# A change to a kernel

A Trainium2 kernel in Tile. Each change is traced through the code before it is run; then its result is given, and at the end why.

## The inputs

From the reference program:

~~~python
kernel_name = 'mk_cond_resid_d1_seqx_r2_324d77'
_drawn_inputs = setup_inputs
def setup_inputs(seed: int=0):
    np.random.seed(seed)
    _w = jnp.asarray
    def _rec_inputs():
        import jax
        import jax.numpy as jnp
        _rk = jax.random.key(seed)
        x = 7.22e-05 + 1 * jax.random.normal(jax.random.fold_in(_rk, 1), (16, 512, 1024), jnp.float32)
        _lenS = 512 - jax.random.randint(jax.random.fold_in(_rk, 7), (16,), 0, max(1, 512 // 4) + 1, jnp.int32)
        _lenS2 = 512 - jax.random.randint(jax.random.fold_in(_rk, 8), (16,), 0, max(1, 512 // 4) + 1, jnp.int32)
        cond_2048 = jax.random.bernoulli(jax.random.fold_in(_rk, 11), 0.5063, (16, 1024)).astype(jnp.float32)
        return (x, cond_2048)
    x, cond_2048 = _rec_inputs()
    def _L0_cond_setup():
        import jax, jax.numpy as jnp
        import numpy as np
        NH = 8
        NEG = -1e+30
        key = jax.random.key(seed)
        k1, k2, k3, k4 = jax.random.split(key, 4)
        B, D, T = (4, 512, 1024)
        x = jax.random.normal(k1, (B, D, T), dtype=jnp.float32)
        mask = jax.random.randint(k2, (B, T), 0, 2).astype(jnp.float32)
        lim = float(np.sqrt(6.0 / (D + D)))
        Wq = jax.random.uniform(k3, (D, D), dtype=jnp.float32, minval=-lim, maxval=lim)
        Wo = jax.random.uniform(k4, (D, D), dtype=jnp.float32, minval=-lim, maxval=lim)
        return {'x': x, 'mask': mask, 'Wq': Wq, 'Wo': Wo}
    _L0_cond_all = _L0_cond_setup()
    _L0_cond_in = {k: v for k, v in _L0_cond_all.items() if k in ('Wq', 'Wo')}
    del _L0_cond_all
    return {'x': x, 'cond_2048': cond_2048, 'L0_cond_Wq': _L0_cond_in['Wq'], 'L0_cond_Wo': _L0_cond_in['Wo']}
def setup_inputs(seed=0):
    import zlib
    import numpy as np
    out = dict(_drawn_inputs(seed))
    spreads = {}
    factors = {}
    for name, (base, spread) in spreads.items():
        noise = np.random.default_rng([zlib.crc32(name.encode()), seed]).standard_normal(out[name].shape)
        drawn = base * np.exp(spread * noise) if base else spread * noise
        out[name] = jnp.asarray(drawn.astype(out[name].dtype))
    for name, factor in factors.items():
        out[name] = (out[name] * factor).astype(out[name].dtype)
    return out
~~~

## The kernel

This version passes the check below.

~~~python
from contextlib import ExitStack
import numpy as np
import concourse.bacc as bacc
import concourse.bass as bass
import concourse.tile as tile
from concourse import mybir
from concourse.bass_utils import run_bass_kernel_spmd
from concourse.masks import make_identity
F32 = mybir.dt.float32
AF = mybir.ActivationFunctionType
ALU = mybir.AluOpType
AX = mybir.AxisListType
PS = bass.MemoryType.PSUM
P = 128
D = 512
T = 1024
H = 8
DK = 64
DC = D // P
TB = T // P
SCALE = 0.125
NEG = -1.0e30
def general_batch(tc, pools, consts, b, x, mask, out):
    nc = tc.nc
    big, wrk, small, ps_s, ps_t, ps_o = pools
    ident, wq, wo = consts
    bs = bass.ds(b, 1)
    xt = big.tile([P, TB, D], F32, name="g_xt")
    nc.sync.dma_start(out=xt, in_=x[bs].rearrange("o (j p) d -> p (o j) d", p=P))
    cm = big.tile([P, T], F32, name="g_cm")
    nc.scalar.dma_start(out=cm, in_=mask[bs].broadcast_to([P, T]))
    rm = small.tile([P, TB], F32, name="g_rm")
    with nc.allow_non_contiguous_dma(reason="mask by token"):
        nc.scalar.dma_start(out=rm, in_=mask[bs].rearrange("o (j p) -> p (o j)", p=P))
    neg = big.tile([P, T], F32, name="g_neg")
    nc.vector.tensor_scalar(neg, cm, -1.0, -NEG, ALU.add, ALU.mult)
    xT = big.tile([P, DC, T], F32, name="g_xT")
    for c in range(DC):
        for g in range(2):
            pt = ps_t.tile([P, 4, P], F32, name="g_pt")
            for k in range(4):
                nc.tensor.transpose(pt[:, k, :], xt[:, 4 * g + k, c * P:(c + 1) * P], ident)
            nc.vector.tensor_copy(xT[:, c, g * 512:(g + 1) * 512], pt.rearrange("p k t -> p (k t)"))
    qT = big.tile([P, DC, T], F32, name="g_qT")
    for e in range(DC):
        for g in range(2):
            pq = ps_o.tile([P, 512], F32, name="g_po")
            for c in range(DC):
                nc.tensor.matmul(pq, lhsT=wq[:, c, e * P:(e + 1) * P], rhs=xT[:, c, g * 512:(g + 1) * 512],
                                 start=(c == 0), stop=(c == DC - 1))
            nc.scalar.copy(qT[:, e, g * 512:(g + 1) * 512], pq)
    v = big.tile([P, TB, D], F32, name="g_v")
    for j in range(TB):
        pt = ps_t.tile([P, 4, P], F32, name="g_pt")
        for e in range(DC):
            nc.tensor.transpose(pt[:, e, :], qT[:, e, j * P:(j + 1) * P], ident)
        nc.vector.tensor_copy(v[:, j, :], pt.rearrange("p k t -> p (k t)"))
    for i in range(TB):
        ctx = wrk.tile([P, D], F32, name="g_ctx")
        for h in range(H):
            r0, e = (h % 2) * DK, h // 2
            ps = ps_s.tile([P, T], F32, name="g_ps")
            for g in range(2):
                nc.tensor.matmul(ps[:, g * 512:(g + 1) * 512], lhsT=qT[r0:r0 + DK, e, i * P:(i + 1) * P],
                                 rhs=qT[r0:r0 + DK, e, g * 512:(g + 1) * 512], start=True, stop=True)
            lg = wrk.tile([P, T], F32, name="g_lg")
            nc.vector.scalar_tensor_tensor(lg, ps, SCALE, cm, ALU.mult, ALU.mult)
            nc.vector.tensor_tensor(lg, lg, neg, ALU.add)
            nc.vector.tensor_scalar(lg, lg, rm[:, i:i + 1], None, ALU.mult)
            mx = small.tile([P, 1], F32, name="g_mx")
            nc.vector.tensor_reduce(mx, lg, AX.X, ALU.max)
            nmx = small.tile([P, 1], F32, name="g_nmx")
            nc.vector.tensor_scalar(nmx, mx, -1.0, None, ALU.mult)
            z = small.tile([P, 1], F32, name="g_z")
            p = wrk.tile([P, T], F32, name="g_p")
            nc.scalar.activation(p, lg, AF.Exp, bias=nmx, scale=1.0, accum_out=z)
            rz = small.tile([P, 1], F32, name="g_rz")
            nc.vector.reciprocal(rz, z)
            pT = wrk.tile([P, TB, P], F32, name="g_pT")
            for g in range(2):
                pt = ps_t.tile([P, 4, P], F32, name="g_pt")
                for k in range(4):
                    nc.tensor.transpose(pt[:, k, :], p[:, (4 * g + k) * P:(4 * g + k + 1) * P], ident)
                nc.scalar.copy(pT[:, 4 * g:4 * g + 4, :], pt)
            pc = ps_o.tile([P, DK], F32, name="g_pc")
            for j in range(TB):
                nc.tensor.matmul(pc, lhsT=pT[:, j, :], rhs=v[:, j, h * DK:(h + 1) * DK],
                                 start=(j == 0), stop=(j == TB - 1))
            nc.vector.tensor_scalar(ctx[:, h * DK:(h + 1) * DK], pc, rz, None, ALU.mult)
        cT = wrk.tile([P, 4, P], F32, name="g_cT")
        pt = ps_t.tile([P, 4, P], F32, name="g_pt")
        for e in range(DC):
            nc.tensor.transpose(pt[:, e, :], ctx[:, e * P:(e + 1) * P], ident)
        nc.scalar.copy(cT, pt)
        po = ps_o.tile([P, 512], F32, name="g_po")
        for e in range(DC):
            nc.tensor.matmul(po, lhsT=cT[:, e, :], rhs=wo[:, e, :], start=(e == 0), stop=(e == DC - 1))
        ot = wrk.tile([P, D], F32, name="g_ot")
        nc.vector.tensor_tensor(ot, po, xt[:, i, :], ALU.add)
        nc.sync.dma_start(out=out[bs, i * P:(i + 1) * P, :].rearrange("o p d -> (o p) d"), in_=ot)
def attention_kernel(tc, x, mask, wq_t, wo_t, out):
    nc = tc.nc
    B = x.shape[0]
    with ExitStack() as c:
        k = c.enter_context(tc.tile_pool(name="k", bufs=1))
        big = c.enter_context(tc.tile_pool(name="big", bufs=1))
        wrk = c.enter_context(tc.tile_pool(name="wrk", bufs=2))
        small = c.enter_context(tc.tile_pool(name="small", bufs=4))
        pss = c.enter_context(tc.tile_pool(name="pss", bufs=1, space=PS))
        pst = c.enter_context(tc.tile_pool(name="pst", bufs=2, space=PS))
        pso = c.enter_context(tc.tile_pool(name="pso", bufs=2, space=PS))
        ident = k.tile([P, P], F32, name="ident")
        make_identity(nc, ident)
        wq = k.tile([P, DC, D], F32, name="wq")
        nc.sync.dma_start(out=wq, in_=wq_t.rearrange("(c p) e -> p c e", p=P))
        wo = k.tile([P, DC, D], F32, name="wo")
        nc.sync.dma_start(out=wo, in_=wo_t.rearrange("(c p) e -> p c e", p=P))
        for b in range(B):
            general_batch(tc, (big, wrk, small, pss, pst, pso), (ident, wq, wo), b, x, mask, out)
def kernel(x, cond_2048, L0_cond_Wq, L0_cond_Wo):
    nc = bacc.Bacc("TRN2", target_bir_lowering=False, num_devices=1)
    arrays = {
        "x_in": np.ascontiguousarray(np.transpose(x, (0, 2, 1))),
        "mask_in": np.ascontiguousarray(cond_2048),
        "wq_in": np.ascontiguousarray(np.transpose(L0_cond_Wq)),
        "wo_in": np.ascontiguousarray(np.transpose(L0_cond_Wo)),
    }
    aps = [nc.dram_tensor(n, a.shape, mybir.dt.from_np(a.dtype), kind="ExternalInput").ap() for n, a in arrays.items()]
    out = nc.dram_tensor("y_out", arrays["x_in"].shape, F32, kind="ExternalOutput").ap()
    with tile.TileContext(nc) as tc:
        attention_kernel(tc, *aps, out)
    r = run_bass_kernel_spmd(nc, [arrays], core_ids=[0])
    return np.ascontiguousarray(np.transpose(r.results[0]["y_out"], (0, 2, 1)))
~~~

## The check

Each version is built for the chip and then run in the instruction-level simulator with its race detector on. The run must end, and the outputs must be finite and agree with the reference within bounds. A version can fail by a data race, a semaphore race, a deadlock, NaN or inf, wrong values, a read of memory that it has not written, or a refusal by the build. The simulator fills memory that was never written with NaN and refuses most reads of bytes that still belong to an earlier tile. Tile gives a tile its slot at its first write; tiles of one tag take their slots in the order in which the code first writes them, while other ready work may be reordered; a deadlock over slots is found when the kernel is built.

## Change 1, to the kernel above

~~~diff
--- before.py
+++ after.py
@@ -7,6 +7,9 @@
 from concourse.bass_utils import run_bass_kernel_spmd
 from concourse.masks import make_identity
 F32 = mybir.dt.float32
+F32R = mybir.dt.float32r
+F16 = mybir.dt.float16
+I32 = mybir.dt.int32
 AF = mybir.ActivationFunctionType
 ALU = mybir.AluOpType
 AX = mybir.AxisListType
@@ -16,10 +19,486 @@
 T = 1024
 H = 8
 DK = 64
+NP = H // 2
 DC = D // P
 TB = T // P
 SCALE = 0.125
 NEG = -1.0e30
+C = 544
+CT = C - 512
+CH = C // 2
+CQ = C + 2
+CM = C
+HG = H // 2
+NMIN = 384
+MMAX = 60.0
+class Fast:
+    def __init__(self, ctx, tc, x, x_nat, mask_t, wq_t, wo_t, out):
+        self.tc, self.nc = tc, tc.nc
+        self.x, self.x_nat, self.out = x, x_nat, out
+        self.B = x.shape[0] // T
+        pool = lambda name, bufs, **k: ctx.enter_context(tc.tile_pool(name=name, bufs=bufs, **k))
+        self.const = pool("const", 1)
+        self.one = pool("one", 1)
+        self.ps_s = pool("ps_s", 2, space=PS)
+        self.ps_av = pool("ps_av", 1, space=PS)
+        self.ps_m = pool("ps_m", 2, space=PS)
+        self.st = {}
+        self.setup(mask_t, wq_t, wo_t)
+    def sb(self, shape, dt, tag, bufs=1):
+        return self.one.tile(shape, dt, tag=tag, bufs=bufs, name=tag)
+    def pm(self, shape):
+        return self.ps_m.tile(shape, F32, tag="m", name="pm")
+    def setup(self, mask_t, wq_t, wo_t):
+        nc, const = self.nc, self.const
+        B = self.B
+        NC = B * TB
+        fixed = lambda name, shape, dt=F32: const.tile(shape, dt, name=name)
+        mt = fixed("mt", [P, B, TB])
+        nc.sync.dma_start(out=mt, in_=mask_t)
+        self.ident = fixed("ident", [P, P])
+        make_identity(nc, self.ident)
+        self.ones8 = fixed("ones8", [H, P])
+        nc.vector.memset(self.ones8, 1.0)
+        tri = fixed("tri", [P, P], F16)
+        nc.vector.memset(tri, 1.0)
+        nc.gpsimd.affine_select(out=tri, in_=tri, pattern=[[1, P]], compare_op=ALU.is_gt, fill=0.0,
+                                base=0, channel_multiplier=-1)
+        on16 = fixed("on16", [P, P], F16)
+        nc.vector.memset(on16, 1.0)
+        def iota(name, shape, pattern, base=0, mult=0, dt=F32):
+            t = fixed(name, shape, dt)
+            nc.gpsimd.iota(t, pattern=pattern, base=base, channel_multiplier=mult,
+                           allow_small_or_imprecise_dtypes=True)
+            return t
+        tok = iota("tok", [P, TB], [[P, TB]], 0, 1)
+        kk = iota("kk", [P, TB - 1], [[P, TB - 1]], P, 0)
+        io8 = iota("io8", [P, TB], [[1, TB]], 0, 0)
+        self.io128 = iota("io128", [P, P], [[1, P]], 0, 0, F16)
+        slot4 = iota("slot4", [P, 4], [[P, 4]], 0, 1)
+        self.row = iota("row", [P, C - NMIN], [[1, C - NMIN]], NMIN, 0)
+        self.id4 = fixed("id4", [P, CT])
+        nc.vector.tensor_tensor(self.id4, self.ident[:, 0:CT], self.ident[:, CT:2 * CT], ALU.add)
+        nc.vector.tensor_tensor(self.id4, self.id4, self.ident[:, 2 * CT:3 * CT], ALU.add)
+        nc.vector.tensor_tensor(self.id4, self.id4, self.ident[:, 3 * CT:], ALU.add)
+        quad = fixed("quad", [P, HG])
+        nc.vector.tensor_reduce(quad, self.ident.rearrange("p (r t) -> p r t", r=HG), AX.X, ALU.add)
+        self.qsel = fixed("qsel", [P, HG, DK])
+        nc.vector.tensor_copy(self.qsel, quad.unsqueeze(2).broadcast_to([P, HG, DK]))
+        self.hsel = fixed("hsel", [H, HG, CT])
+        h4 = fixed("h4", [H, HG])
+        nc.vector.tensor_tensor(h4, self.ident[:H, 0:HG], self.ident[:H, HG:H], ALU.add)
+        nc.vector.tensor_copy(self.hsel, h4.unsqueeze(2).broadcast_to([H, HG, CT]))
+        self.dsel = fixed("dsel", [H, H + 2])
+        nc.vector.tensor_copy(self.dsel[:, :H], self.ident[:H, :H])
+        nc.vector.tensor_reduce(self.dsel[:, H:], self.ident[:H, :H].rearrange("h (g r) -> h g r", g=2), AX.X, ALU.add)
+        mb = self.sb([P, B, TB], F32, "v", 6)
+        nc.vector.tensor_scalar(mb, mt, 0.5, None, ALU.is_gt)
+        mh = self.sb([P, B, TB], F16, "v", 6)
+        nc.vector.tensor_copy(mh, mb)
+        pr = self.pm([P, B, TB])
+        nc.tensor.matmul(pr, lhsT=tri, rhs=mh, start=True, stop=False)
+        for s in range(1, TB):
+            nc.tensor.matmul(pr[:, :, s:], lhsT=on16, rhs=mh[:, :, :TB - s], start=False, stop=(s == TB - 1))
+        pn = self.pm([P, B])
+        for j in range(TB):
+            nc.tensor.matmul(pn, lhsT=on16, rhs=mh[:, :, j], start=(j == 0), stop=(j == TB - 1))
+        self.n = fixed("n", [P, B])
+        nc.vector.tensor_copy(self.n, pn)
+        base = self.sb([P, B, TB], F32, "v", 6)
+        nc.vector.tensor_tensor(base, tok.unsqueeze(1).broadcast_to([P, B, TB]), pr, ALU.subtract)
+        nc.vector.tensor_tensor(base, base, self.n.unsqueeze(2).broadcast_to([P, B, TB]), ALU.add)
+        slot = self.sb([P, B, TB], F32, "v", 6)
+        nc.vector.tensor_tensor(slot, pr, base, ALU.subtract)
+        nc.vector.tensor_tensor(slot, slot, mb, ALU.mult)
+        nc.vector.tensor_tensor(slot, slot, base, ALU.add)
+        slf = slot.rearrange("p b j -> p (b j)")
+        ge = self.sb([P, NC, TB - 1], F32, "q")
+        nc.vector.tensor_tensor(ge, slf.unsqueeze(2).broadcast_to([P, NC, TB - 1]),
+                                kk.unsqueeze(1).broadcast_to([P, NC, TB - 1]), ALU.is_ge)
+        hi = self.sb([P, NC], F32, "v", 6)
+        nc.vector.tensor_reduce(hi, ge, AX.X, ALU.add)
+        self.lo = fixed("lo", [P, NC], F16)
+        nc.vector.scalar_tensor_tensor(self.lo, hi, -float(P), slf, ALU.mult, ALU.add)
+        oh = self.sb([P, NC, TB], F32, "xm", 2)
+        nc.vector.tensor_tensor(oh, hi.unsqueeze(2).broadcast_to([P, NC, TB]),
+                                io8.unsqueeze(1).broadcast_to([P, NC, TB]), ALU.is_equal)
+        self.oht = fixed("oht", [P, B, TB, TB], F16)
+        tj = tok.unsqueeze(2).broadcast_to([P, TB, TB])
+        for b in range(B):
+            nc.vector.tensor_tensor(self.oht[:, b], oh[:, b * TB:(b + 1) * TB, :], tj, ALU.mult)
+        self.hit = fixed("hit", [P, B, 4])
+        nc.vector.tensor_tensor(self.hit, slot4.unsqueeze(1).broadcast_to([P, B, 4]),
+                                self.n.unsqueeze(2).broadcast_to([P, B, 4]), ALU.is_lt)
+        tslot = fixed("tslot", [P, 1])
+        junk = self.sb([P, CT], F32, "v", 6)
+        nc.vector.tensor_tensor(junk, self.id4, self.row[:, 512 - NMIN:], ALU.mult)
+        nc.vector.tensor_reduce(tslot, junk, AX.X, ALU.add)
+        self.hit_t = fixed("hit_t", [P, B])
+        nc.vector.tensor_scalar(self.hit_t, self.n, tslot, None, ALU.is_gt)
+        self.npad = fixed("npad", [P, B])
+        nc.vector.tensor_scalar(self.npad, self.n, -1.0, float(C), ALU.mult, ALU.add)
+        self.ok = fixed("ok", [P, B])
+        t1 = fixed("t1", [P, B])
+        nc.vector.tensor_scalar(self.ok, self.n, float(NMIN), None, ALU.is_ge)
+        nc.vector.tensor_scalar(t1, self.n, float(C), None, ALU.is_le)
+        nc.vector.tensor_tensor(self.ok, self.ok, t1, ALU.mult)
+        eq = self.sb([P, B, TB], F32, "v", 6)
+        nc.vector.tensor_tensor(eq, mt, mb, ALU.is_equal)
+        eqs = fixed("eqs", [P, B])
+        nc.vector.tensor_reduce(eqs, eq, AX.X, ALU.add)
+        eqh = fixed("eqh", [P, B], F16)
+        nc.vector.tensor_copy(eqh, eqs)
+        pe = self.pm([P, B])
+        nc.tensor.matmul(pe, lhsT=on16, rhs=eqh, start=True, stop=True)
+        nc.vector.tensor_scalar(t1, pe, float(T), None, ALU.is_equal)
+        nc.vector.tensor_tensor(self.ok, self.ok, t1, ALU.mult)
+        self.w = {}
+        for name, src in (("q", wq_t), ("o", wo_t)):
+            hi = fixed("w" + name + "h", [P, DC, D], F32R)
+            lo = fixed("w" + name + "l", [P, DC, D], F32R)
+            for c in range(DC):
+                raw = self.sb([P, D], F32, "xa", 13)
+                nc.scalar.dma_start(out=raw, in_=src[c * P:(c + 1) * P, :])
+                nc.vector.tensor_copy(hi[:, c, :], raw)
+                nc.vector.tensor_tensor(lo[:, c, :], raw, hi[:, c, :].bitcast(F32), ALU.subtract)
+            self.w[name] = hi, lo
+        self.xh = fixed("xh", [P, DC, CQ], F32R)
+        self.xl = fixed("xl", [P, DC, CQ], F32R)
+        for t in (self.xh, self.xl):
+            nc.gpsimd.memset(t[:, :, CM + 1:].bitcast(F32), 0.0)
+        self.vt = []
+        for k in range(2):
+            t = fixed(f"vt{k}", [P, H, DK])
+            nc.gpsimd.memset(t, 0.0)
+            self.vt.append(t)
+    def index(self, b):
+        nc = self.nc
+        s = self.st[b] = {"xa": [], "xx": [], "v": [], "c": []}
+        ol = self.sb([P, TB, P], F16, "tmp", 2)
+        lo = self.lo[:, b * TB:(b + 1) * TB]
+        nc.vector.tensor_tensor(ol, self.io128.unsqueeze(1).broadcast_to([P, TB, P]),
+                                lo.unsqueeze(2).broadcast_to([P, TB, P]), ALU.is_equal)
+        pi = self.pm([P, TB])
+        for j in range(TB):
+            nc.tensor.matmul(pi, lhsT=ol[:, j, :], rhs=self.oht[:, b, j, :], start=(j == 0), stop=(j == TB - 1))
+        s["idx"] = self.sb([P, TB], I32, "idx", 4)
+        nc.vector.tensor_scalar(s["idx"], pi, float(b * T), None, ALU.add)
+        s["hr"] = self.sb([P, C - NMIN], F32, "hr", 2)
+        nc.vector.tensor_scalar(s["hr"], self.row, self.n[:, b:b + 1], None, ALU.is_lt)
+        s["nh"] = self.sb([P, C - NMIN], F32, "nh", 3)
+        nc.vector.tensor_scalar(s["nh"], self.row, self.n[:, b:b + 1], None, ALU.is_ge)
+    def rows(self, b, j, tile, n=P):
+        s = self.st[b]
+        self.nc.gpsimd.indirect_dma_start(out=tile[:n], out_offset=None, in_=self.x,
+                                          in_offset=bass.IndirectOffsetOnAxis(ap=s["idx"][:n, j:j + 1], axis=0))
+        return tile
+    def gather(self, b, j):
+        if j < 4:
+            self.st[b]["xa"].append(self.rows(b, j, self.sb([P, D], F32, "xa", 13)))
+        else:
+            self.st[b]["xt"] = self.rows(b, 4, self.sb([P, D], F32, "xt", 1), CT)
+    def mean(self, b, c):
+        nc, s = self.nc, self.st[b]
+        if c == 0:
+            s["ms"] = self.sb([P, DC], F32, "ms", 2)
+        t = self.sb([P, T], F32, "xm", 2)
+        nc.sync.dma_start(out=t, in_=self.x_nat[b, c * P:(c + 1) * P, :])
+        nc.scalar.activation(t, t, AF.Copy, scale=1.0 / T, accum_out=s["ms"][:, c:c + 1])
+    def xsplit(self, dst, src):
+        nc = self.nc
+        nc.vector.tensor_copy(self.xh[dst], src)
+        nc.vector.tensor_tensor(self.xl[dst], src, self.xh[dst].bitcast(F32), ALU.subtract)
+    def xt(self, b, c):
+        nc, s = self.nc, self.st[b]
+        if c < DC:
+            pt = self.pm([P, 4, P])
+            for k in range(4):
+                nc.tensor.transpose(pt[:, k, :], s["xa"][k][:, c * P:(c + 1) * P], self.ident)
+            self.xsplit((slice(None), c, slice(0, 512)), pt.rearrange("p k t -> p (k t)"))
+        else:
+            pt = self.pm([P, DC, CT])
+            for k in range(DC):
+                nc.tensor.transpose(pt[:, k, :], s["xt"][:CT, k * P:(k + 1) * P], self.ident[:CT, :CT])
+            self.xsplit((slice(None), slice(None), slice(512, C)), pt)
+            self.xsplit((slice(None), slice(None), CM), s["ms"])
+    def query(self, b, e, g):
+        nc, s = self.nc, self.st[b]
+        if e == 0 and g == 0:
+            s["q"] = self.sb([P, DC, CQ], F32, "q")
+        cols = slice(0, CH) if g == 0 else slice(CH, CQ)
+        pq = self.pm([P, CQ - CH])[:, :cols.stop - cols.start]
+        wh, wl = self.w["q"]
+        k = 0
+        for c in range(DC):
+            for w, xx in ((wh, self.xh), (wh, self.xl), (wl, self.xh)):
+                nc.tensor.matmul(pq, lhsT=w[:, c, e * P:(e + 1) * P], rhs=xx[:, c, cols],
+                                 start=(k == 0), stop=(k == 3 * DC - 1))
+                k += 1
+        nc.scalar.copy(s["q"][:, e, cols], pq)
+    def qsplit(self, b, e):
+        nc, s = self.nc, self.st[b]
+        q = s["q"][:, e, :C]
+        nc.vector.tensor_tensor(q[:, NMIN:], q[:, NMIN:], s["hr"], ALU.mult)
+        hl = self.sb([P, 2, C], F16, "hl", 1)
+        nc.vector.tensor_copy(hl[:, 0, :], q)
+        nc.vector.tensor_tensor(hl[:, 1, :], q, hl[:, 0, :], ALU.subtract)
+        xx = self.sb([P, 4, C], F16, "xx", 5)
+        lo, up = slice(0, DK), slice(DK, P)
+        nc.sync.dma_start(out=xx[lo, 0:2, :], in_=hl[lo, :, :])
+        nc.sync.dma_start(out=xx[up, 0, :], in_=hl[lo, 1, :])
+        nc.sync.dma_start(out=xx[up, 1, :], in_=hl[lo, 0, :])
+        nc.sync.dma_start(out=xx[lo, 2:4, :], in_=hl[up, :, :])
+        nc.sync.dma_start(out=xx[up, 2, :], in_=hl[up, 1, :])
+        nc.sync.dma_start(out=xx[up, 3, :], in_=hl[up, 0, :])
+        s["xx"].append(xx)
+    def squares(self, v, dst):
+        nc = self.nc
+        sq = self.sb([P, H, DK], F32, "tmp", 2)
+        nc.vector.tensor_tensor(sq, v, v, ALU.mult)
+        nc.vector.tensor_reduce(dst, sq, AX.X, ALU.add)
+    def value(self, b, e):
+        nc, s = self.nc, self.st[b]
+        if e == 0:
+            s["sd"] = self.sb([P, DC + 1, H], F32, "sd")
+        pv = self.pm([P, 4, P])
+        if e < DC:
+            for k in range(4):
+                nc.tensor.transpose(pv[:, k, :], s["q"][:, e, k * P:(k + 1) * P], self.ident)
+            v = self.sb([P, 4, P], F32, "v", 6)
+            nc.scalar.copy(v, pv)
+            s["v"].append(v)
+            self.squares(v.rearrange("p k (h d) -> p (k h) d", h=2), s["sd"][:, e, :])
+        else:
+            s["vt"] = self.vt[b % 2]
+            for k in range(DC):
+                nc.tensor.transpose(pv[:CT, k, :], s["q"][:, k, 512:C], self.ident)
+            for h in range(H):
+                r = h % HG * CT
+                src, dst = pv[:CT, h // 2, h % 2 * DK:h % 2 * DK + DK], s["vt"][r:r + CT, h, :]
+                nc.vector.tensor_copy(dst, src) if h % 2 else nc.scalar.copy(dst, src)
+            self.squares(s["vt"], s["sd"][:, DC, :])
+            s["mq"] = self.sb([P, DC], F32, "mq", 3)
+            nc.vector.tensor_copy(s["mq"], s["q"][:, :, CM])
+    def shift(self, b):
+        nc, s = self.nc, self.st[b]
+        sm = self.sb([P, H], F32, "sm", 2)
+        nc.vector.tensor_reduce(sm.rearrange("p (e h) -> p e h", h=2),
+                                s["sd"][:, :DC, :].rearrange("p e (k h) -> p e h k", h=2), AX.X, ALU.max)
+        nc.vector.tensor_tensor(sm, sm, s["sd"][:, DC, :], ALU.max)
+        pt = self.pm([H, P])
+        nc.tensor.transpose(pt, sm, self.ident)
+        m8 = self.sb([H, 1], F32, "m8", 2)
+        nc.vector.tensor_reduce(m8, pt, AX.X, ALU.max)
+        dg = self.sb([H, H + 2], F32, "dg", 2)
+        nc.vector.tensor_scalar(dg, self.dsel, m8, -SCALE, ALU.mult, ALU.mult)
+        pb = self.pm([P, H + 2])
+        nc.tensor.matmul(pb[:, :H], lhsT=self.ones8, rhs=dg[:, :H], start=True, stop=True)
+        nc.tensor.matmul(pb[:, H:], lhsT=self.hsel.rearrange("h r t -> h (r t)"), rhs=dg[:, H:], start=True, stop=True)
+        s["nm"] = self.sb([P, H + 2], F32, "nm", 2)
+        nc.vector.tensor_copy(s["nm"], pb)
+        okm = self.sb([P, H], F32, "okm")
+        nc.vector.tensor_scalar(okm, s["nm"][:, :H], -MMAX, None, ALU.is_ge)
+        ok1 = self.sb([P, 1], F32, "ok1")
+        nc.vector.tensor_reduce(ok1, okm, AX.X, ALU.min)
+        nc.vector.tensor_tensor(self.ok[:, b:b + 1], self.ok[:, b:b + 1], ok1, ALU.mult)
+        s["corr"] = self.sb([P, H + 2], F32, "corr", 3)
+        nc.scalar.activation(s["corr"], s["nm"], AF.Exp)
+        nc.vector.tensor_scalar(s["corr"], s["corr"], self.npad[:, b:b + 1], None, ALU.mult)
+    def before(self, b):
+        L = lambda f, *a: lambda: f(b, *a)
+        u = [(0, L(self.mean, c)) for c in range(DC)]
+        u += [(0.45, L(self.xt, c)) for c in range(DC)] + [(0.2, L(self.xt, DC))]
+        for e in range(DC):
+            u += [(1.37, L(self.query, e, 0)), (1.37, L(self.query, e, 1)), (0, L(self.qsplit, e)), (0.45, L(self.value, e))]
+        return u + [(0.45, L(self.value, DC)), (0.3, L(self.shift))]
+    def scores(self, b, p, i):
+        nc, s = self.nc, self.st[b]
+        if "z" not in s:
+            s["z"] = self.sb([P, H, 4], F32, "z", 2)
+            s["zt"] = self.sb([P, 2], F32, "zt", 2)
+        if i is None:
+            pt = self.ps_s.tile([P, 2, 512], F32, tag="s", name="pss")
+            for a in range(2):
+                for g in range(2):
+                    for r in range(HG):
+                        xx, k = s["xx"][2 * p + r // 2], r % 2
+                        nc.tensor.matmul(pt[r * CT:(r + 1) * CT, g, :CH], lhsT=xx[:, 2 * k, 512:C],
+                                         rhs=xx[:, 2 * k + a, g * CH:(g + 1) * CH], start=(a == 0), stop=(a == 1))
+            t = self.sb([P, C], F32, "pt", 2)
+            nc.scalar.activation(t.rearrange("p (g c) -> p g c", g=2), pt[:, :, :CH], AF.Exp,
+                                 bias=s["nm"][:, H + p:H + p + 1], scale=SCALE, accum_out=s["zt"][:, p:p + 1])
+            s["pt"] = s.get("pt", []) + [t]
+            return None
+        res = []
+        xx = s["xx"][p]
+        for k in range(2):
+            h = 2 * p + k
+            pt = self.ps_s.tile([P, 2, 512], F32, tag="s", name="pss")
+            for a in range(2):
+                for g in range(2):
+                    nc.tensor.matmul(pt[:, g, :CH], lhsT=xx[:, 2 * k, i * P:(i + 1) * P],
+                                     rhs=xx[:, 2 * k + a, g * CH:(g + 1) * CH], start=(a == 0), stop=(a == 1))
+            t = self.sb([P, C], F32, "p", 4)
+            nc.scalar.activation(t.rearrange("p (g c) -> p g c", g=2), pt[:, :, :CH], AF.Exp,
+                                 bias=s["nm"][:, h:h + 1], scale=SCALE, accum_out=s["z"][:, h, i:i + 1])
+            res.append(t)
+        return res
+    def attend(self, b, p, i, ps):
+        nc, s = self.nc, self.st[b]
+        if i == 0:
+            s["pav"] = self.ps_av.tile([P, 2, 512], F32, tag="av", name="pav")
+        for g in range(2):
+            for k in range(2):
+                if i < 4:
+                    v, e = s["v"][p][:, i, k * DK:(k + 1) * DK], ps[k]
+                else:
+                    v, e = s["vt"][:, 2 * p + k, :], s["pt"][p // 2]
+                nc.tensor.matmul(s["pav"][k * DK:(k + 1) * DK, g, :CH], lhsT=v, rhs=e[:, g * CH:(g + 1) * CH],
+                                 start=(i == 0), stop=(i == 4))
+        if i == 4:
+            c = self.sb([P, C], F32, "c", 4)
+            nc.scalar.copy(c.rearrange("p (g c) -> p g c", g=2), s["pav"][:, :, :CH])
+            s["c"].append(c)
+    def recip(self, b, p):
+        nc, s = self.nc, self.st[b]
+        hs = slice(2 * p, 2 * p + 2)
+        r = self.sb([P, 2, 4], F32, "r", 2)
+        nc.vector.tensor_tensor(r, s["z"][:, hs, :], s["corr"][:, hs].unsqueeze(2).broadcast_to([P, 2, 4]), ALU.subtract)
+        nc.vector.tensor_scalar(r, r, 1e-35, None, ALU.max)
+        nc.vector.reciprocal(r, r)
+        nc.vector.tensor_tensor(r, r, self.hit[:, b, :].unsqueeze(1).broadcast_to([P, 2, 4]), ALU.mult)
+        s["rx"] = self.sb([P, 4, 2, DK], F32, "rx", 2)
+        nc.vector.tensor_copy(s["rx"], r.rearrange("p h k -> p k h").unsqueeze(3).broadcast_to([P, 4, 2, DK]))
+    def norm(self, b, p):
+        nc, s = self.nc, self.st[b]
+        if p == 0:
+            s["ch"] = self.sb([P, NP, 512], F32R, "ch")
+            s["cl"] = self.sb([P, NP, 512], F32R, "cl")
+        pt = self.pm([P, 4, P])
+        for i in range(4):
+            nc.tensor.transpose(pt[:, i, :], s["rx"][:, i, :, :].rearrange("p h d -> p (h d)"), self.ident)
+        c = s["c"][p][:, :512]
+        nc.vector.tensor_tensor(c, c, pt.rearrange("p k t -> p (k t)"), ALU.mult)
+        nc.vector.scalar_tensor_tensor(c[:, NMIN:], s["nh"][:, :512 - NMIN], s["mq"][:, p:p + 1], c[:, NMIN:], ALU.mult, ALU.add)
+        nc.vector.tensor_copy(s["ch"][:, p, :], c)
+        nc.vector.tensor_tensor(s["cl"][:, p, :], c, s["ch"][:, p, :].bitcast(F32), ALU.subtract)
+    def recip_tail(self, b):
+        nc, s = self.nc, self.st[b]
+        r = self.sb([P, 2], F32, "rt", 2)
+        nc.vector.tensor_tensor(r, s["zt"], s["corr"][:, H:], ALU.subtract)
+        nc.vector.tensor_scalar(r, r, 1e-35, None, ALU.max)
+        nc.vector.reciprocal(r, r)
+        nc.vector.tensor_scalar(r, r, self.hit_t[:, b:b + 1], None, ALU.mult)
+        s["rxt"] = self.sb([P, 2, HG, DK], F32, "rxt")
+        for g in range(2):
+            nc.vector.tensor_scalar(s["rxt"][:, g], self.qsel, r[:, g:g + 1], None, ALU.mult)
+    def norm_tail(self, b):
+        nc, s = self.nc, self.st[b]
+        pt = self.pm([P, NP, CT])
+        for p in range(NP):
+            nc.tensor.matmul(pt[:, p, :], lhsT=s["rxt"][:, p // 2, p % 2 * 2:p % 2 * 2 + 2, :].rearrange("p h d -> p (h d)"),
+                             rhs=self.id4, start=True, stop=True)
+        c4 = self.sb([P, NP, P], F32, "tmp", 2)
+        nc.vector.tensor_copy(c4[:, :, CT:], s["mq"].unsqueeze(2).broadcast_to([P, NP, P - CT]))
+        for p in range(NP):
+            nc.vector.tensor_tensor(c4[:, p, :CT], s["c"][p][:, 512:], pt[:, p, :], ALU.mult)
+        fix = self.sb([P, NP, CT], F32, "fix")
+        nc.vector.tensor_tensor(fix, s["nh"][:, 512 - NMIN:].unsqueeze(1).broadcast_to([P, NP, CT]),
+                                s["mq"].unsqueeze(2).broadcast_to([P, NP, CT]), ALU.mult)
+        nc.vector.tensor_tensor(c4[:, :, :CT], c4[:, :, :CT], fix, ALU.add)
+        s["cth"] = self.sb([P, NP, P], F32R, "cth")
+        s["ctl"] = self.sb([P, NP, P], F32R, "ctl")
+        nc.vector.tensor_copy(s["cth"], c4)
+        nc.vector.tensor_tensor(s["ctl"], c4, s["cth"].bitcast(F32), ALU.subtract)
+    def late(self, b, j):
+        self.st[b].setdefault("xi", {})[j] = self.rows(b, j, self.sb([P, D], F32, "xi", 4))
+    def project(self, b, i):
+        nc, s = self.nc, self.st[b]
+        po = self.pm([P, D])
+        wh, wl = self.w["o"]
+        ch, cl = (s["ch"], s["cl"]) if i < 4 else (s["cth"], s["ctl"])
+        cols = slice(i * P, (i + 1) * P) if i < 4 else slice(0, P)
+        k = 0
+        for e in range(DC):
+            for a, w in ((ch, wh), (cl, wh), (ch, wl)):
+                nc.tensor.matmul(po, lhsT=a[:, e, cols], rhs=w[:, e, :], start=(k == 0), stop=(k == 3 * DC - 1))
+                k += 1
+        if i == 4:
+            s["ub"] = self.sb([P, D], F32, "ub")
+            nc.scalar.copy(s["ub"][0:64], po[64:128])
+            nc.scalar.copy(s["ub"][64:128], po[64:128])
+        x = s["xa"][i] if i < 4 else s["xi"][4]
+        nc.vector.tensor_tensor(x, po, x, ALU.add)
+        self.scatter(b, i, x)
+    def rest(self, b, j):
+        s = self.st[b]
+        x = s["xi"][j]
+        self.nc.vector.tensor_tensor(x, x, s["ub"], ALU.add)
+        self.scatter(b, j, x)
+    def scatter(self, b, j, x):
+        idx = self.st[b]["idx"][:, j:j + 1]
+        self.nc.gpsimd.indirect_dma_start(out=self.out, out_offset=bass.IndirectOffsetOnAxis(ap=idx, axis=0),
+                                          in_=x, in_offset=None)
+    def run(self, flag):
+        B = self.B
+        L = lambda f, *a: lambda: f(*a)
+        S = [(p, i) for p in range(NP) for i in range(4)]
+        S.insert(4, (0, None))
+        S.insert(13, (1, None))
+        N = len(S)
+        for b in range(min(B, 2)):
+            self.index(b)
+            for j in range(5):
+                self.gather(b, j)
+        for _, f in self.before(0):
+            f()
+        todo = []
+        for b in range(B + 1):
+            pre, post, free = [], [], {}
+            if b >= 1:
+                o = b - 1
+                post = [(0, L(self.recip, o, 3)), (0, L(self.recip_tail, o)), (0.45, L(self.norm, o, 3)), (0.5, L(self.norm_tail, o)),
+                        (2.6, L(self.project, o, 4))] + [(0, L(self.rest, o, j)) for j in range(5, TB)]
+                post += [(2.6, L(self.project, o, i)) for i in range(4)]
+                free[0] = [L(self.late, o, j) for j in range(4, TB)]
+            if b + 1 < B:
+                pre = self.before(b + 1)
+                if b:
+                    for j in range(5):
+                        free.setdefault(1 + j, []).append(L(self.gather, b + 1, j))
+            if b + 2 < B:
+                pre = pre[:-4] + [(0.5, L(self.index, b + 2))] + pre[-4:]
+            misc = post[:-2] + pre + post[-2:] if pre else post
+            if b == B:
+                for f in todo + free[0] + [f for _, f in misc]:
+                    f()
+                break
+            total = sum(c for c, _ in misc)
+            done, pos = 0.0, 0
+            for st, (p, i) in enumerate(S):
+                for f in free.get(st, []):
+                    f()
+                ps = self.scores(b, p, i)
+                for f in todo:
+                    f()
+                goal = total * (st + 1) / N
+                while pos < len(misc) and (done + misc[pos][0] / 2 <= goal or st == N - 1):
+                    misc[pos][1]()
+                    done += misc[pos][0]
+                    pos += 1
+                todo = []
+                if i is not None:
+                    todo = [L(self.attend, b, p, i, ps)]
+                if (i == 3 and p % 2) or i is None:
+                    q = p if i == 3 else 2 * p
+                    todo.append(L(self.attend, b, q, 4, None))
+                    if q < 3:
+                        todo += [L(self.recip, b, q), L(self.norm, b, q)]
+            self.st.pop(b - 2, None)
+        bad = self.const.tile([1, 1], F32, name="bad")
+        self.nc.vector.tensor_reduce(bad, self.ok[0:1, :], AX.X, ALU.add)
+        self.nc.vector.tensor_scalar(flag, bad, -1.0, float(B), ALU.mult, ALU.add)
 def general_batch(tc, pools, consts, b, x, mask, out):
     nc = tc.nc
     big, wrk, small, ps_s, ps_t, ps_o = pools
@@ -98,36 +577,50 @@
         ot = wrk.tile([P, D], F32, name="g_ot")
         nc.vector.tensor_tensor(ot, po, xt[:, i, :], ALU.add)
         nc.sync.dma_start(out=out[bs, i * P:(i + 1) * P, :].rearrange("o p d -> (o p) d"), in_=ot)
-def attention_kernel(tc, x, mask, wq_t, wo_t, out):
+def general(tc, x, mask, wq_t, wo_t, out, B):
     nc = tc.nc
+    xb = x.rearrange("(b t) d -> b t d", t=T)
+    ob = out.rearrange("(b t) d -> b t d", t=T)
+    with ExitStack() as c:
+        pool = lambda name, bufs, **k: c.enter_context(tc.tile_pool(name=name, bufs=bufs, **k))
+        k = pool("g_k", 1)
+        pools = (pool("g_big", 1), pool("g_wrk", 2), pool("g_small", 4),
+                 pool("g_pss", 1, space=PS), pool("g_pst", 2, space=PS), pool("g_pso", 2, space=PS))
+        ident = k.tile([P, P], F32, name="g_ident")
+        make_identity(nc, ident)
+        wq = k.tile([P, DC, D], F32, name="g_wq")
+        nc.sync.dma_start(out=wq, in_=wq_t.rearrange("(c p) e -> p c e", p=P))
+        wo = k.tile([P, DC, D], F32, name="g_wo")
+        nc.scalar.dma_start(out=wo, in_=wo_t.rearrange("(c p) e -> p c e", p=P))
+        with tc.For_i(0, B, 1) as b:
+            general_batch(tc, pools, (ident, wq, wo), b, xb, mask, ob)
+def attention_kernel(tc, x, x_nat, mask_t, mask, wq_t, wo_t, out):
+    nc = tc.nc
+    B = x.shape[0] // T
+    with tc.tile_pool(name="flag", bufs=1) as fp:
+        flag = fp.tile([1, 1], I32, name="flag")
+        with ExitStack() as ctx:
+            Fast(ctx, tc, x, x_nat, mask_t, wq_t, wo_t, out).run(flag)
+        bad = nc.values_load(flag, min_val=0, max_val=B)
+        with tc.If(bad > 0):
+            general(tc, x, mask, wq_t, wo_t, out, B)
+def arrays_of(x, cond_2048, L0_cond_Wq, L0_cond_Wo):
     B = x.shape[0]
-    with ExitStack() as c:
-        k = c.enter_context(tc.tile_pool(name="k", bufs=1))
-        big = c.enter_context(tc.tile_pool(name="big", bufs=1))
-        wrk = c.enter_context(tc.tile_pool(name="wrk", bufs=2))
-        small = c.enter_context(tc.tile_pool(name="small", bufs=4))
-        pss = c.enter_context(tc.tile_pool(name="pss", bufs=1, space=PS))
-        pst = c.enter_context(tc.tile_pool(name="pst", bufs=2, space=PS))
-        pso = c.enter_context(tc.tile_pool(name="pso", bufs=2, space=PS))
-        ident = k.tile([P, P], F32, name="ident")
-        make_identity(nc, ident)
-        wq = k.tile([P, DC, D], F32, name="wq")
-        nc.sync.dma_start(out=wq, in_=wq_t.rearrange("(c p) e -> p c e", p=P))
-        wo = k.tile([P, DC, D], F32, name="wo")
-        nc.sync.dma_start(out=wo, in_=wo_t.rearrange("(c p) e -> p c e", p=P))
-        for b in range(B):
-            general_batch(tc, (big, wrk, small, pss, pst, pso), (ident, wq, wo), b, x, mask, out)
-def kernel(x, cond_2048, L0_cond_Wq, L0_cond_Wo):
-    nc = bacc.Bacc("TRN2", target_bir_lowering=False, num_devices=1)
-    arrays = {
-        "x_in": np.ascontiguousarray(np.transpose(x, (0, 2, 1))),
+    return {
+        "x_in": np.ascontiguousarray(np.transpose(x, (0, 2, 1))).reshape(B * T, D),
+        "x_nat_in": np.ascontiguousarray(x),
+        "mask_t_in": np.ascontiguousarray(np.transpose(cond_2048.reshape(B, TB, P), (2, 0, 1))),
         "mask_in": np.ascontiguousarray(cond_2048),
         "wq_in": np.ascontiguousarray(np.transpose(L0_cond_Wq)),
         "wo_in": np.ascontiguousarray(np.transpose(L0_cond_Wo)),
     }
+def kernel(x, cond_2048, L0_cond_Wq, L0_cond_Wo):
+    nc = bacc.Bacc("TRN2", target_bir_lowering=False, num_devices=1)
+    arrays = arrays_of(x, cond_2048, L0_cond_Wq, L0_cond_Wo)
     aps = [nc.dram_tensor(n, a.shape, mybir.dt.from_np(a.dtype), kind="ExternalInput").ap() for n, a in arrays.items()]
     out = nc.dram_tensor("y_out", arrays["x_in"].shape, F32, kind="ExternalOutput").ap()
     with tile.TileContext(nc) as tc:
         attention_kernel(tc, *aps, out)
     r = run_bass_kernel_spmd(nc, [arrays], core_ids=[0])
-    return np.ascontiguousarray(np.transpose(r.results[0]["y_out"], (0, 2, 1)))
+    B, d, t = x.shape
+    return np.ascontiguousarray(np.transpose(r.results[0]["y_out"].reshape(B, t, d), (0, 2, 1)))
~~~

### Trace

1. Hunks in order.
- Constants: new dtypes, C=544, CT=32, CH=272, CQ=546, NMIN=384, NP=4.
- Class `Fast`: pools `const` and `one`; PSUM pools `ps_s`, `ps_av`, `ps_m`; indirect gathers and scatters through `idx`; an `ok` flag per batch.
- `general` wraps the old `general_batch` in `For_i` under `tc.If(bad > 0)`.
- `attention_kernel` and `kernel`: x flattened to [B*T, D], plus a channel-major copy and a token-major mask.

2. PSUM. `ps_s` holds 2 tiles of 4 KiB (4 banks), `ps_av` one of 4 KiB (2), `ps_m` 2 of one bank: 8 banks. `general` opens its pools after the `ExitStack` closes: `g_ps` 2, `g_pt` 2, `g_po` 2, `g_pc` 2, again 8. Both fit exactly.

3. SBUF in bytes per partition, rounded to 32.
- `const`: small tables 7872, weights 4×8192=32768, `xh`/`xl` 2×8736=17472, `vt` 4096, `bad` 32: 62240.
- `one`: v 12288, q 8736, xm 8192, xa 26624, tmp 4096, idx/hr/nh 3328, xt 2048, hl 2176, xx 21760, pt 4352, p 8704, c 8704, rx 4096, ch/cl 16384, rxt 2048, fix 512, cth/ctl 4096, xi 8192, ub 2048, and about 1408 for the rest: 149792.
- With `flag` the sum is 212064. The Trainium skill's SBUF page gives 224−16=208 KiB, that is 212992. About 900 bytes remain: tight, but it fits.

4. Is the slot permutation right? `tri` keeps 1 where i−p>0, so the matmul gives an exclusive prefix; shifted `on16` matmuls add the earlier blocks. `slot` is pr for mask 1 and tok−pr+n otherwise. `lo` ≤ 127 and token numbers ≤ 1023 are exact in F16. `pi` holds one term per slot; adding b*T gives a row below 16384. Every row of `out` is scattered once, by j=0..7.

5. Tag `v` in setup has 6 buffers and seven tiles: mb, mh, base, slot, hi, junk, eq. `eq` reads `mb` in its own first write. Would it need mb's slot? Slots come from a free pool; `mh` is free after the `pn` matmuls, and base, hi and junk also end early. No wait on `mb` is forced.

6. Tag `xt` has one buffer, yet `gather(0,4)` and `gather(1,4)` both precede `before(0)`. The second gather waits for transposes printed later. Those need `ident`, `ps_m` and the first `xt` only; nothing in `before(0)` uses the gpsimd queue. They can be scheduled ahead, so no cycle.

7. Tags `ch`/`cl` have one buffer. `norm(b,0)` writes them near st 5, while `project(b-1,2)` and `project(b-1,3)` sit in `post[-2:]`, after `pre`. Can this lock? In `norm`, the PSUM tile is consumed by the multiply into `c` before `ch` is touched, so `ps_m` is returned. The late projects follow `pre(b+1)`, which needs v slots (freed by attend), xx slots (freed by scores) and q (freed by value of b). Attend needs a c slot, and `c(b-1,*)` is released by `norm_tail(b-1)`, run at st 0. None needs the new `ch`. It stalls but drains.

8. Other depths at a middle trip b: xa holds b−1, b, b+1, 12 of 13. idx holds b−1..b+2, 4 of 4. nh has b, b+1, b+2, since `norm_tail(b-1)` came first. hr: `index(b+2)` precedes `qsplit(b+1,3)`, giving 2 of 2. Last trip: `pre` is empty and `misc=post`; at b=B, `todo` runs the final two attends before `recip(o,3)`.

9. Accumulation bits. Tail scores: for each r the output is rows r*32..r*32+32 of bank g, one quadrant, one group, a=0 starts and a=1 adds. `pav`: k picks rows 0–63 or 64–127, so quadrants are disjoint; groups stay open i=0..4. S places (0,None) at 4 and (1,None) at 13, and each p receives i=0..3 before 4. The Trainium skill's PSUM page makes clearing per bank × quadrant, so no group clears another. `pb` and `norm_tail` start several groups in one bank, but each is a single matmul on its own columns.

10. Score math. `xx` slot 0 is [hi;lo], slot 1 [lo;hi]; slot 0 against 0 and 1 gives the full product in F16 pairs. With one shift per head, exp is symmetric, so `p` serves as rhs with keys on partitions. Padded keys have q=0 and add exp(nm) each; `corr`=npad·exp(nm) removes that. Valid n keeps z−corr positive; 1e-35 guards it.

11. Masked rows. The reference path multiplies logits by `rm`, giving a uniform mean over T. Here column CM carries the mean of x, query projects it, `mq` reads q[:, :, 544], outside the hr multiply on :C. Slots 384..543 get nh·mq; slots 544..639 get mq through `c4[:, :, CT:]`; j=5..7 add `ub` from po rows 64–127, all mean rows.

12. Tail selectors. `hsel` gives head%4 = partition//32, `dsel` the half, so nm[:, H+g] is the shift of head 4g+p//32; `qsel` and `id4` invert that layout. `vt` is zero off its quadrant block by the memset, so K=128 sums one head. Both copies out of `pv` read partitions 0–31.

13. First reads and legality. Column 545 of `xh`/`xl` is zeroed through a F32 bitcast; 0–511, 512–543 and 544 come from the three `xsplit` forms. The F32R operands are otherwise written as F32R by vector instructions; whether the builder objects to the bitcast memset is not shown, and zero needs no rounding. GpSimd touches SBUF only. PSUM writes are all from TensorE in fp32. Two-input vector instructions start both SBUF inputs at partition 0.

14. Guard. If a batch has n outside 384..544, a shift above 60 or a non-binary mask, `ok` is 0 and `general` recomputes everything; its DRAM writes follow the scatters by tracked dependence. With p=0.5063 the mean n is about 518, so 544 may be exceeded in some batch; the result stays right either way.

15. Weighing: no certain fault is found. The residual risks are the SBUF margin, a builder rule on F32R, and slot scheduling. The riskiest new access is the single-buffered `ch`, written by `norm(b,0)` while older projects still read it; it is closed by the tag's release after all accessors and by `norm` consuming its PSUM tile before `ch`. The forecast is a pass.

Verdict before the run: it passes the check (chance of passing: 82 in 100).

### Result

The version passed the check.

## Why change 1 passed

A near version was refused by the build:

~~~text
ValueError: Not enough space for pool "one" with 154.40625 kb per partition, max_allocated=0 in MemoryType.SB. There was 147.03125 kb per partition left
  Pool allocated at kernel.py:40
  line 623, in kernel: attention_kernel(tc, *aps, out)
  line 600, in attention_kernel: with tc.tile_pool(name="flag", bufs=1) as fp:
~~~

From that version to this one:

~~~diff
--- before.py
+++ after.py
@@ -121,5 +121,5 @@
         self.lo = fixed("lo", [P, NC], F16)
         nc.vector.scalar_tensor_tensor(self.lo, hi, -float(P), slf, ALU.mult, ALU.add)
-        oh = self.sb([P, NC, TB], F32, "c4")
+        oh = self.sb([P, NC, TB], F32, "xm", 2)
         nc.vector.tensor_tensor(oh, hi.unsqueeze(2).broadcast_to([P, NC, TB]),
                                 io8.unsqueeze(1).broadcast_to([P, NC, TB]), ALU.is_equal)
@@ -159,5 +159,5 @@
             lo = fixed("w" + name + "l", [P, DC, D], F32R)
             for c in range(DC):
-                raw = self.sb([P, D], F32, "xa", 14)
+                raw = self.sb([P, D], F32, "xa", 13)
                 nc.scalar.dma_start(out=raw, in_=src[c * P:(c + 1) * P, :])
                 nc.vector.tensor_copy(hi[:, c, :], raw)
@@ -196,5 +196,5 @@
     def gather(self, b, j):
         if j < 4:
-            self.st[b]["xa"].append(self.rows(b, j, self.sb([P, D], F32, "xa", 14)))
+            self.st[b]["xa"].append(self.rows(b, j, self.sb([P, D], F32, "xa", 13)))
         else:
             self.st[b]["xt"] = self.rows(b, 4, self.sb([P, D], F32, "xt", 1), CT)
@@ -241,5 +241,5 @@
         q = s["q"][:, e, :C]
         nc.vector.tensor_tensor(q[:, NMIN:], q[:, NMIN:], s["hr"], ALU.mult)
-        hl = self.sb([P, 2, C], F16, "hl", 2)
+        hl = self.sb([P, 2, C], F16, "hl", 1)
         nc.vector.tensor_copy(hl[:, 0, :], q)
         nc.vector.tensor_tensor(hl[:, 1, :], q, hl[:, 0, :], ALU.subtract)
@@ -400,5 +400,5 @@
             nc.tensor.matmul(pt[:, p, :], lhsT=s["rxt"][:, p // 2, p % 2 * 2:p % 2 * 2 + 2, :].rearrange("p h d -> p (h d)"),
                              rhs=self.id4, start=True, stop=True)
-        c4 = self.sb([P, NP, P], F32, "c4")
+        c4 = self.sb([P, NP, P], F32, "tmp", 2)
         nc.vector.tensor_copy(c4[:, :, CT:], s["mq"].unsqueeze(2).broadcast_to([P, NP, P - CT]))
         for p in range(NP):
~~~

The recorded failure of the near version was SBUF space: the tag sizes times the counts in pool `one` had to fit what was left. The near version's message says pool `one` needed 154.40625 kb with 147.03125 kb left, so it was 7.375 KiB (7552 bytes) too large.

The differing lines remove 8320 bytes:
- Tag `c4` disappears. `oh` is NC·TB·4 = 128·8·4 = 4096 bytes and had set that tag's size. It moves to `self.sb([P, NC, TB], F32, "xm", 2)`, whose [P, T] tiles are already 4096 bytes. The `c4` tile of 2048 bytes moves to `"tmp", 2`, where `ol` and `sq` are already 2048. Neither host tag grows.
- `"xa", 13` instead of 14 saves 2048.
- `"hl", 1` instead of 2 saves 2176.

Then 154.40625 − 8.125 = 146.28125 KiB, or 149792 bytes, against 150560 left: 768 bytes spare. Each of the three savings is needed, since the smallest, 2048, exceeds 768.

The smaller counts still suffice. Three batches of four `xa` tiles make 12, and one `hl` only makes `qsplit` wait for its six DMAs. The deciding rule comes from the message and Tile's pool rule: tiles of one tag share `bufs` slots sized to the largest.

On a chip. No chip run of this version is shown, and a pass in the simulator leaves that open.

The trace in hindsight. Step 3 decided it: its 149792 bytes for `one` is exactly the message's 154.40625 KiB less the 8.125 KiB removed. Its "About 900 bytes remain" is false. The message leaves 150560 bytes, so 768 remain; the trace's 62272 bytes for `const` and `flag` on a 212992-byte limit would leave 150720, and the 160-byte gap is not explained by printed lines.

Step 15 ranked `ch` as the riskiest access, while the near version failed on space, which it listed only as residual. Step 13 left open the builder's view of the F32R memset; the build's acceptance settles it. The pass also settles the slot doubts of steps 5 to 8 for build and simulator. Which branch of step 14 ran is not shown.

To carry over. When a rewrite fills SBUF to within a few KiB, add up each tag as its largest tile times its buffers. Check that a tile moved to another tag does not enlarge it and that each reduced count still covers the tiles alive together.
